# A change to a kernel

A Trainium2 kernel in Tile for eight cores. Each change is traced through the code before it is run; then its result is given, and at the end why.

## The reference

~~~python
import numpy as np
import jax
import jax.numpy as jnp
def _softmax(x, axis=-1):
    return jax.nn.softmax(x, axis=axis)
def _gelu(x):
    return jax.nn.gelu(x, approximate=True)
def _silu(x):
    return jax.nn.silu(x)
def _sigmoid(x):
    return jax.nn.sigmoid(x)
def _layernorm(x, axis=-1, eps=1e-05):
    m = jnp.mean(x, axis=axis, keepdims=True)
    v = jnp.var(x, axis=axis, keepdims=True)
    return (x - m) / jnp.sqrt(v + eps)
def _scatter_add(tgt, idx, src, axis=0):
    return tgt.at[idx].add(src)
def _segment_sum(src, seg, n):
    return jax.ops.segment_sum(src, seg, n)
kernel_name = 'mk_xattn_ffn_d1_seqx_r2_a8d380'
def setup_float32(seed: int=0):
    np.random.seed(seed)
    _w = jnp.asarray
    def _rec_inputs():
        import jax
        import jax.numpy as jnp
        _rk = jax.random.key(0)
        x = -0.000125 + 0.9999 * jax.random.normal(jax.random.fold_in(_rk, 1), (2, 1024, 2048), jnp.float32)
        _lenS = 1024 - jax.random.randint(jax.random.fold_in(_rk, 7), (2,), 0, max(1, 1024 // 4) + 1, jnp.int32)
        _lenS2 = 2048 - jax.random.randint(jax.random.fold_in(_rk, 8), (2,), 0, max(1, 2048 // 4) + 1, jnp.int32)
        _ctx_4096P = jax.random.normal(jax.random.fold_in(_rk, 11), (2, 16, 2048), jnp.float32)
        _ctx_4096c = jax.random.dirichlet(jax.random.fold_in(_rk, 511), 0.3 * jnp.ones((16,), jnp.float32), (2, 2048))
        _ctx_4096t = jnp.einsum('bsk,bkd->bsd', _ctx_4096c, _ctx_4096P)
        _ctx_4096t = _ctx_4096t * jax.lax.rsqrt(jnp.mean(jnp.square(_ctx_4096t)) + 1e-12) * 0.953939
        ctx_4096 = -5.72187e-05 + 0.999849 * (_ctx_4096t + 0.3 * jax.random.normal(jax.random.fold_in(_rk, 611), (2, 2048, 2048), jnp.float32))
        return (x, ctx_4096)
    x, ctx_4096 = _rec_inputs()
    def _L0_xattn_setup():
        import jax, jax.numpy as jnp
        import numpy as np
        QMIN = 0.0
        QMAX = 255.0
        def fake_quant(x, scale, zp):
            s = scale.reshape(())
            z = zp.reshape(())
            q = jnp.clip(jnp.round(x / s + z), QMIN, QMAX)
            return (q - z) * s
        key = jax.random.key(0)
        k1, k2 = jax.random.split(key)
        B, M, K, N = (4, 1024, 2048, 2048)
        x1 = jax.random.normal(k1, (B, M, K), dtype=jnp.float32)
        x2 = jax.random.normal(k2, (B, K, N), dtype=jnp.float32)
        x1_scale = jnp.full((1,), 8.0 / 255.0, dtype=jnp.float32)
        x1_zp = jnp.full((1,), 128.0, dtype=jnp.float32)
        x2_scale = jnp.full((1,), 8.0 / 255.0, dtype=jnp.float32)
        x2_zp = jnp.full((1,), 128.0, dtype=jnp.float32)
        return {'x1': x1, 'x2': x2, 'x1_scale': x1_scale, 'x1_zp': x1_zp, 'x2_scale': x2_scale, 'x2_zp': x2_zp}
    _L0_xattn_all = _L0_xattn_setup()
    _L0_xattn_in = {k: v for k, v in _L0_xattn_all.items() if k in ('x1_scale', 'x1_zp', 'x2_scale', 'x2_zp')}
    del _L0_xattn_all
    def _L0_ffn_setup():
        import jax, jax.numpy as jnp
        import numpy as np
        B, T, D_IN, D_OUT = (8, 1024, 2048, 2048)
        N_LORAS, RANK = (16, 32)
        SCALING = 1.0
        key = jax.random.key(0)
        ks = jax.random.split(key, 8)
        std = 1.0 / D_IN ** 0.5
        x = jax.random.normal(ks[0], (B, T, D_IN), dtype=jnp.float32)
        idx = jax.random.randint(ks[1], (B,), 0, N_LORAS)
        gate = jax.nn.one_hot(idx, N_LORAS, dtype=jnp.float32)
        kernel = jax.random.normal(ks[2], (D_IN, D_OUT), dtype=jnp.float32) * std
        bias = jnp.zeros((D_OUT,), dtype=jnp.float32)
        lora_A = jax.random.normal(ks[3], (N_LORAS, RANK, D_IN), dtype=jnp.float32) * std
        lora_B = jax.random.normal(ks[4], (N_LORAS, D_OUT, RANK), dtype=jnp.float32) * 0.01
        lora_A_shared = jax.random.normal(ks[5], (RANK, D_IN), dtype=jnp.float32) * std
        lora_B_shared = jax.random.normal(ks[6], (D_OUT, RANK), dtype=jnp.float32) * 0.01
        return {'x': x, 'gate': gate, 'kernel': kernel, 'bias': bias, 'lora_A': lora_A, 'lora_B': lora_B, 'lora_A_shared': lora_A_shared, 'lora_B_shared': lora_B_shared}
    _L0_ffn_all = _L0_ffn_setup()
    _L0_ffn_in = {k: v for k, v in _L0_ffn_all.items() if k in ('gate', 'kernel', 'bias', 'lora_A', 'lora_B', 'lora_A_shared', 'lora_B_shared')}
    del _L0_ffn_all
    return {'x': x, 'ctx_4096': ctx_4096, 'L0_xattn_x1_scale': _L0_xattn_in['x1_scale'], 'L0_xattn_x1_zp': _L0_xattn_in['x1_zp'], 'L0_xattn_x2_scale': _L0_xattn_in['x2_scale'], 'L0_xattn_x2_zp': _L0_xattn_in['x2_zp'], 'L0_ffn_gate': _L0_ffn_in['gate'], 'L0_ffn_kernel': _L0_ffn_in['kernel'], 'L0_ffn_bias': _L0_ffn_in['bias'], 'L0_ffn_lora_A': _L0_ffn_in['lora_A'], 'L0_ffn_lora_B': _L0_ffn_in['lora_B'], 'L0_ffn_lora_A_shared': _L0_ffn_in['lora_A_shared'], 'L0_ffn_lora_B_shared': _L0_ffn_in['lora_B_shared']}
def reference_float32(x, ctx_4096, L0_xattn_x1_scale, L0_xattn_x1_zp, L0_xattn_x2_scale, L0_xattn_x2_zp, L0_ffn_gate, L0_ffn_kernel, L0_ffn_bias, L0_ffn_lora_A, L0_ffn_lora_B, L0_ffn_lora_A_shared, L0_ffn_lora_B_shared):
    import jax
    import jax.numpy as jnp
    def _L0_xattn_ref(x1, x2, x1_scale, x1_zp, x2_scale, x2_zp):
        import jax, jax.numpy as jnp
        import numpy as np
        QMIN = 0.0
        QMAX = 255.0
        def fake_quant(x, scale, zp):
            s = scale.reshape(())
            z = zp.reshape(())
            q = jnp.clip(jnp.round(x / s + z), QMIN, QMAX)
            return (q - z) * s
        q1 = fake_quant(x1, x1_scale, x1_zp)
        q2 = fake_quant(x2, x2_scale, x2_zp)
        return jnp.matmul(q1, q2)
    def _L0_ffn_ref(x, gate, kernel, bias, lora_A, lora_B, lora_A_shared, lora_B_shared):
        import jax, jax.numpy as jnp
        import numpy as np
        B, T, D_IN, D_OUT = (8, 1024, 2048, 2048)
        N_LORAS, RANK = (16, 32)
        SCALING = 1.0
        base_out = jnp.matmul(x, kernel) + bias
        b = gate.shape[0]
        x_flat = x.reshape(b, -1, x.shape[-1])
        A_eff = jnp.einsum('bn,nri->bri', gate, lora_A)
        B_eff = jnp.einsum('bn,nor->bor', gate, lora_B)
        Ax = jnp.einsum('bri,bti->btr', A_eff, x_flat)
        delta_flat = jnp.einsum('bor,btr->bto', B_eff, Ax)
        Ax_s = jnp.einsum('ri,bti->btr', lora_A_shared, x_flat)
        delta_flat = delta_flat + jnp.einsum('or,btr->bto', lora_B_shared, Ax_s)
        delta = delta_flat.reshape(x.shape[:-1] + (kernel.shape[-1],))
        return base_out + (SCALING * delta).astype(base_out.dtype)
    x = x + _L0_xattn_ref(_layernorm(x, axis=-1), ctx_4096, L0_xattn_x1_scale, L0_xattn_x1_zp, L0_xattn_x2_scale, L0_xattn_x2_zp)
    x = x + _L0_ffn_ref(_layernorm(x, axis=-1), L0_ffn_gate, L0_ffn_kernel, L0_ffn_bias, L0_ffn_lora_A, L0_ffn_lora_B, L0_ffn_lora_A_shared, L0_ffn_lora_B_shared)
    return x
_drawn_inputs = setup_float32
def setup_float32(seed=0):
    import zlib
    import numpy as np
    out = dict(_drawn_inputs(seed))
    spreads = {'L0_ffn_bias': (0.0, 2.0)}
    factors = {'L0_ffn_gate': 8.0,
     'L0_ffn_lora_A': 8.0,
     'L0_ffn_lora_B': 8.0,
     'L0_ffn_lora_A_shared': 29.247,
     'L0_ffn_lora_B_shared': 29.643,
     'L0_ffn_kernel': 8.0}
    for name, (base, spread) in spreads.items():
        noise = np.random.default_rng([zlib.crc32(name.encode()), seed]).standard_normal(out[name].shape)
        drawn = base * np.exp(spread * noise) if base else spread * noise
        out[name] = jnp.asarray(drawn.astype(out[name].dtype))
    for name, factor in factors.items():
        out[name] = (out[name] * factor).astype(out[name].dtype)
    return out
def setup_inputs():
    return {k: jnp.asarray(v).astype(jnp.bfloat16) for k, v in setup_float32(0).items()}
def reference(**inputs):
    out = reference_float32(**{k: v.astype(jnp.float32) for k, v in inputs.items()})
    return jax.tree.map(lambda v: v.astype(jnp.bfloat16), out)
~~~

## The kernel

This version passes the check below.

~~~python
import concourse.bass as bass
from concourse import mybir
from concourse.libnrt import CoreAddress, logical_to_physical_core_id, get_dma_mask_from_physical
ALL = ("core_a", "core_b", "hbm")
F32 = mybir.dt.float32
F16 = mybir.dt.float16
BF16 = mybir.dt.bfloat16
OP = mybir.AluOpType
ACT = mybir.ActivationFunctionType
ENG = mybir.EngineType
PSUM = bass.MemoryType.PSUM
P = 128
D = 2048
KT = 16
NCH = 4
CH = 512
EPS = 1e-5
MAGIC = 1024.0
LAG = 1
NOUT = 14
def input_shard_spec():
    return {
        "x": ("core_a", ("core_b", "hbm"), None),
        "ctx_4096": ("core_a", None, None),
        "L0_ffn_lora_A": (None, None, ALL),
        "L0_ffn_lora_B": (None, ALL, None),
        "L0_ffn_lora_A_shared": (None, ALL),
        "L0_ffn_lora_B_shared": (ALL, None),
    }
def kernel(tc, ins, outs):
    nc = tc.nc
    x = ins["x"][:, :, :].rearrange("b (m p) d -> (b m) p d", p=P)
    ctx = ins["ctx_4096"][:, :, :].rearrange("b (k p) d -> (b k) p d", p=P)
    w = ins["L0_ffn_kernel"][:, :].rearrange("(k p) (n c) -> n p k c", p=P, c=CH)
    out = outs[0][:, :, :].rearrange("b s d -> (b s) d").rearrange("(r m p) d -> m p r d", m=2, p=P)
    is0 = nc.sync.partition_id() == 0
    groups = [list(range(8))]
    with (
        tc.tile_pool(name="const", bufs=1) as cst,
        tc.tile_pool(name="main", bufs=1) as big,
        tc.tile_pool(name="acc", bufs=6, space=PSUM) as accp,
        tc.tile_pool(name="tp", bufs=2, space=PSUM) as tpp,
        tc.manual_schedule(engines={ENG.PE, ENG.DVE, ENG.Activation, ENG.SP, ENG.Pool}),
    ):
        V, S, G, T = nc.vector, nc.scalar, nc.gpsimd, nc.tensor
        off = 0
        def at(shape, dt, name):
            nonlocal off
            n = {F32: 4, F16: 2, BF16: 2}[dt]
            for s in shape[1:]:
                n *= s
            t = big.tile(shape, dt, name=name, offset=off)
            off += (n + 31) // 32 * 32
            return t
        q2 = [at([P, D], F16, f"q2_{k}") for k in range(KT)]
        w_sb = [at([P, KT, CH], BF16, f"w_{n}") for n in range(NCH)]
        minoff = off
        qns = [at([P, D], F16, f"qn_{m}") for m in range(2)]
        q1t = at([P, KT, 2 * P], F16, "q1t")
        xs = [at([P, D], BF16, f"x_{m}") for m in range(2)]
        x1 = [at([P, D], F32, f"x1_{m}") for m in range(2)]
        hoff = off
        h = [at([P, D], BF16, f"h_{m}") for m in range(2)]
        ht = at([P, KT, 2 * P], BF16, "ht")
        off = hoff
        la = at([P, 4, 256], BF16, "la")
        gm = at([P, 4, 8, 32], BF16, "gm")
        lb = at([P, 1024], BF16, "lb")
        sbt = at([P, 8, 8, 8], BF16, "sbt")
        off = 0
        recv = at([P, 7, 2, D], BF16, "recv")
        sm = [at([P, 8, P], BF16, f"s{i}") for i in range(4)]
        off = minoff
        t1 = [at([P, 8, 256], BF16, f"t1_{p}") for p in range(2)]
        mine = [at([P, D], BF16, f"mine_{m}") for m in range(2)]
        t1.append(at([P, 8, 256], BF16, "t1_2"))
        def c_(shape, dt, name):
            return cst.tile(shape, dt, name=name)
        scrow = c_([1, 4], BF16, "scrow")
        gT = c_([16, 8], BF16, "gT")
        las = c_([32, 256], BF16, "las")
        lbs = c_([P, 2, 32], BF16, "lbs")
        aeff = c_([P, KT, 64], BF16, "aeff")
        baug = c_([65, D], BF16, "baug")
        for c0, c1 in ((0, 512), (512, 1024), (1024, 2048)):
            nc.sync.dma_start(out=xs[0][:, c0:c1], in_=x[0][:, c0:c1])
        for i, (q, k) in enumerate(((nc.scalar, "x1_scale"), (nc.scalar, "x1_zp"), (G, "x2_scale"), (G, "x2_zp"))):
            k = "L0_xattn_" + k
            q.dma_start(out=scrow[:, i : i + 1], in_=ins[k][:].unsqueeze(0))
        G.dma_start(out=gT[:], in_=ins["L0_ffn_gate"][:, :].rearrange("g n -> n g"))
        nc.sync.dma_start(out=q2[0][:].bitcast(BF16), in_=ctx[0])
        nc.sync.dma_start(out=xs[1][:], in_=x[1])
        nc.sync.dma_start(out=q2[1][:].bitcast(BF16), in_=ctx[1])
        nc.sync.dma_start(out=la[:], in_=ins["L0_ffn_lora_A"][:, :, :].rearrange("(c j) r i -> (j r) c i", c=4))
        nc.sync.dma_start(out=lb[:], in_=ins["L0_ffn_lora_B"][:, :, :].rearrange("n (oh ol) r -> (n oh) (ol r)", oh=8))
        nc.sync.dma_start(out=las[:], in_=ins["L0_ffn_lora_A_shared"][:, :])
        nc.sync.dma_start(out=lbs[:], in_=ins["L0_ffn_lora_B_shared"][:, :].rearrange("(t p) r -> p t r", p=P))
        for k in range(2, KT):
            nc.sync.dma_start(out=q2[k][:].bitcast(BF16), in_=ctx[k])
            if k == 4:
                nc.sync.dma_start(out=baug[64:65, :], in_=ins["L0_ffn_bias"][:].unsqueeze(0))
        for n in range(NCH):
            for q in range(4):
                nc.sync.dma_start(out=w_sb[n][:, 4 * q : 4 * q + 4, :], in_=w[n][:, 4 * q : 4 * q + 4, :])
        ones1 = c_([1, P], BF16, "ones1")
        G.memset(ones1[:], 1.0)
        idb = c_([P, P], BF16, "idb")
        id16 = c_([P, P], F16, "id16")
        for t in (idb, id16):
            G.memset(t[:], 1.0)
            G.affine_select(out=t[:], in_=t[:], compare_op=OP.is_equal, fill=0.0, base=0, pattern=[[-1, P]], channel_multiplier=1)
        ea = c_([16, 4, P], BF16, "ea")
        eav = ea[:].rearrange("n c p -> n (c p)")
        G.memset(eav, 1.0)
        G.affine_select(out=eav, in_=eav, compare_op=OP.is_ge, fill=0.0, base=0, pattern=[[1, 512]], channel_multiplier=-32)
        G.affine_select(out=eav, in_=eav, compare_op=OP.is_ge, fill=0.0, base=31, pattern=[[-1, 512]], channel_multiplier=32)
        eb = c_([16, P], BF16, "eb")
        G.memset(eb[:], 1.0)
        G.affine_select(out=eb[:], in_=eb[:], compare_op=OP.is_ge, fill=0.0, base=0, pattern=[[1, P]], channel_multiplier=-8)
        G.affine_select(out=eb[:], in_=eb[:], compare_op=OP.is_ge, fill=0.0, base=7, pattern=[[-1, P]], channel_multiplier=8)
        epst = c_([P, 1], F32, "epst")
        V.memset(epst[:], EPS)
        magt = c_([P, 1], F32, "magt")
        V.memset(magt[:], MAGIC)
        axt = [c_([65, P], BF16, f"axt{m}") for m in range(2)]
        for m in range(2):
            V.memset(axt[m][64:65, :], 1.0)
        dmy = c_([P, 1], F32, "dmy")
        S.activation(dmy[:], epst[:], ACT.Sqrt)
        d32f = c_([P, 32], F32, "d32f")
        d8f = c_([P, 8], F32, "d8f")
        i8 = c_([32, 8, 32], BF16, "i8")
        G.tensor_copy(i8[:], idb[0:32, 0:32].unsqueeze(1).broadcast_to([32, 8, 32]))
        psc = tpp.tile([P, 4], F32, name="tp")
        T.matmul(psc[:], ones1[:], scrow[:], start=True, stop=True)
        sf = c_([P, 4], F32, "sf")
        inv = c_([P, 4], F32, "inv")
        o12 = c_([P, 4], F32, "o12")
        inv1, inv2 = inv[:, 0:1], inv[:, 2:3]
        o1, o2 = o12[:, 1:2], o12[:, 3:4]
        def bn(st, src, n):
            V.bn_stats(st[:, n, :], src[:, n * CH : (n + 1) * CH])
        def stats(st, m, pre, between=None, scale=1.0, bias=None):
            mv = c_([P, 2], F32, f"{pre}mv{m}")
            V.bn_aggr(mv[:], st[:].rearrange("p n s -> p (n s)"))
            sd = c_([P, 1], F32, f"{pre}sd{m}")
            S.activation(sd[:], mv[:, 1:2], ACT.Sqrt, bias=epst[:] if bias is None else bias, scale=scale)
            if between:
                between()
            rstd = c_([P, 1], F32, f"{pre}rs{m}")
            V.reciprocal(rstd[:], sd[:])
            return mv, rstd
        a_st = [c_([P, NCH, 6], F32, f"ast{m}") for m in range(2)]
        b_st = [c_([P, NCH, 6], F32, f"bst{m}") for m in range(2)]
        bn(a_st[0], xs[0], 0)
        bn(a_st[0], xs[0], 1)
        V.reduce_sum(d32f[:], idb[:].rearrange("p (j r) -> p r j", r=32), axis=mybir.AxisListType.X)
        V.reduce_sum(d8f[:], idb[:].rearrange("p (j o) -> p o j", o=8), axis=mybir.AxisListType.X)
        bn(a_st[0], xs[0], 2)
        S.copy(sf[:], psc[:])
        S.activation(o12[:], psc[:], ACT.Identity, bias=magt[:])
        ssq = c_([P, 2], F32, "ssq")
        S.activation(ssq[:, 0:1], psc[:, 0:1], ACT.Square)
        S.activation(ssq[:, 1:2], psc[:, 0:1], ACT.Square, scale=EPS**0.5)
        bn(a_st[0], xs[0], 3)
        ss = c_([P, 1], F32, "ss")
        no1 = c_([P, 1], F32, "no1")
        nso2 = c_([P, 1], F32, "nso2")
        nD_o1 = c_([P, 1], F32, "nD_o1")
        G.tensor_scalar(no1[:], o1, -1.0, None, OP.mult)
        G.tensor_tensor(ss[:], sf[:, 0:1], sf[:, 2:3], OP.mult)
        G.tensor_scalar(nD_o1[:], o1, -float(D), None, OP.mult)
        G.tensor_scalar(nso2[:], o2, ss[:], -1.0, OP.mult, OP.mult)
        warm = accp.tile([P, P], F32, name="acc")
        def warm_up(n):
            for _ in range(n):
                T.matmul(warm[:], idb[:], idb[:], start=True, stop=True)
        warm_up(26)
        gmb = c_([P, 8, 8], BF16, "gmb")
        rep = c_([P, 5, 8], F32, "rep")
        def gate_mats():
            psr = tpp.tile([P, 5, 8], F32, name="tp")
            for c in range(4):
                T.matmul(psr[:, c, :], ea[:, c, :], gT[:], start=True, stop=True)
            T.matmul(psr[:, 4, :], eb[:], gT[:], start=True, stop=True)
            S.copy(rep[:], psr[:])
            warm_up(18)
            for c in range(4):
                G.tensor_tensor(gm[:, c], rep[:, c, :].unsqueeze(2).broadcast_to([P, 8, 32]), d32f[:].unsqueeze(1).broadcast_to([P, 8, 32]), OP.mult)
            G.tensor_tensor(gmb[:], rep[:, 4, :].unsqueeze(2).broadcast_to([P, 8, 8]), d8f[:].unsqueeze(1).broadcast_to([P, 8, 8]), OP.mult)
        H = D // 2
        rsums = [c_([P, 1], F32, f"rsum{m}") for m in range(2)]
        def clip(t):
            V.tensor_scalar(t, t, MAGIC, MAGIC + 255.0, OP.max, OP.min)
        def quant_x(m, mv, rstd):
            a = rstd
            nb = c_([P, 1], F32, f"qnb{m}")
            V.scalar_tensor_tensor(nb[:], mv[:, 0:1], a[:], o1, OP.mult, OP.subtract)
            h0, h1 = slice(0, H), slice(H, D)
            V.tensor_scalar(qns[m][:, h0], xs[m][:, h0], a[:], nb[:], OP.mult, OP.subtract)
            V.tensor_scalar(qns[m][:, h1], xs[m][:, h1], a[:], nb[:], OP.mult, OP.subtract)
            clip(qns[m][:, h0])
            clip(qns[m][:, h1])
        def xtrans(m, g, pool):
            tp = pool.tile([P, 4, P], F16, name="tp" if pool is tpp else "acc")
            for j in range(4):
                k = 4 * g + j
                T.transpose(tp[:, j, :], qns[m][:, k * P : (k + 1) * P], id16[:])
            return tp
        def xevac(m, g, tp, on_act):
            dst = q1t[:, 4 * g : 4 * g + 4, m * P : (m + 1) * P]
            if on_act:
                S.activation(dst, tp[:], ACT.Identity, bias=no1[:])
            else:
                V.tensor_scalar(dst, tp[:], o1, None, OP.subtract)
        def rowsum(m):
            S.activation(qns[m][:], qns[m][:], ACT.Copy, accum_out=rsums[m][:])
        def x1_init(m):
            ncor = c_([P, 1], F32, f"ncor{m}")
            G.tensor_scalar(ncor[:], rsums[m][:], nD_o1[:], nso2[:], OP.add, OP.mult)
            G.tensor_scalar(x1[m][:], xs[m][:], ncor[:], 1.0, OP.add, OP.mult)
        def quant_dve(k):
            V.tensor_scalar(q2[k][:], q2[k][:].bitcast(BF16), inv2, o2, OP.mult, OP.add)
        def quant_pool(k):
            G.tensor_scalar(q2[k][:], q2[k][:].bitcast(BF16), inv2, o2, OP.mult, OP.add)
        def quant_act(k):
            S.activation(q2[k][:], q2[k][:].bitcast(BF16), ACT.Identity, bias=o2, scale=inv2)
        acc0 = [accp.tile([P, CH], F32, name="acc") for n in range(NCH)]
        acc1 = {}
        def g1(ps, k, m, n):
            T.matmul(ps[:], q1t[:, k, m * P : (m + 1) * P], q2[k][:, n * CH : (n + 1) * CH], start=(k == 0), stop=(k == KT - 1))
        def g1row(k, m):
            for n in range(NCH if m == 0 else 2):
                g1(acc0[n] if m == 0 else acc1[n], k, m, n)
        def ctx0h1():
            gate_mats()
            V.reciprocal(inv[:], sf[:])
            V.tensor_scalar(q2[0][:, H:], q2[0][:, H:].bitcast(BF16), inv2, o2, OP.mult, OP.add)
        mv, rstd = stats(a_st[0], 0, "a", between=ctx0h1, scale=ssq[:, 0:1], bias=ssq[:, 1:2])
        S.activation(q2[0][:, :H], q2[0][:, :H].bitcast(BF16), ACT.Identity, bias=o2, scale=inv2)
        quant_x(0, mv, rstd)
        tps = [xtrans(0, g, tpp if g < 2 else accp) for g in range(4)]
        clip(q2[0][:, :H])
        xevac(0, 0, tps[0], True)
        clip(q2[0][:, H:])
        for g in range(1, 4):
            xevac(0, g, tps[g], True)
        quant_pool(1)
        g1row(0, 0)
        bn(a_st[1], xs[1], 0)
        bn(a_st[1], xs[1], 1)
        bn(a_st[1], xs[1], 2)
        bn(a_st[1], xs[1], 3)
        sa = c_([P, 8, 2, 64], BF16, "sa")
        sb = c_([64, 8, 256], BF16, "sb")
        psa = accp.tile([P, 2, 8, 32], F32, name="acc")
        psas = accp.tile([P, 2, 8, 32], F32, name="acc")
        psb = tpp.tile([P, 8, 8, 8], F32, name="tp")
        psbs = tpp.tile([32, 256], F32, name="tp")
        for it in range(2):
            for c in range(4):
                T.matmul(psa[:, it].rearrange("p g r -> p (g r)"), la[:, c, it * P : (it + 1) * P], gm[:, c].rearrange("p g r -> p (g r)"), start=(c == 0), stop=(c == 3))
        for ch in range(8):
            T.matmul(psb[:, ch].rearrange("p g o -> p (g o)"), lb[:, ch * P : (ch + 1) * P], gmb[:].rearrange("p g o -> p (g o)"), start=True, stop=True)
        for it in range(2):
            T.matmul(psas[:, it].rearrange("p g r -> p (g r)"), las[:, it * P : (it + 1) * P], i8[:].rearrange("q g r -> q (g r)"), start=True, stop=True)
        for t in range(2):
            T.matmul(psbs[:, t * P : (t + 1) * P], lbs[:, t, :], idb[:], start=True, stop=True)
        quant_pool(2)
        mv, rstd = stats(a_st[1], 1, "a", between=lambda: clip(q2[1][:]), scale=ssq[:, 0:1], bias=ssq[:, 1:2])
        S.copy(sa[:, :, :, 0:32], psa[:].rearrange("p t g r -> p g t r"))
        S.copy(sbt[:], psb[:])
        S.copy(sa[:, :, :, 32:64], psas[:].rearrange("p t g r -> p g t r"))
        S.copy(sb[32:64, 0, :], psbs[:])
        quant_x(1, mv, rstd)
        g1row(1, 0)
        sbv = sb[0:32].rearrange("r g (o c q) -> r c g o q", c=8, q=4)
        for q in range(4):
            G.tensor_copy(sbv[:, :, :, :, q], sbt[32 * q : 32 * q + 32])
        G.tensor_copy(sb[32:64, 1:8, :], sb[32:64, 0, :].unsqueeze(1).broadcast_to([32, 7, 256]))
        with tc.collective(replica_groups=groups, shared_outs=[aeff[:], baug[0:64, :]], sems=2) as cc:
            inc = cc.remote_dma_broadcast_einops(aeff[:].rearrange("p (s t) r -> p s (t r)", t=2), sa[:].rearrange("p g t r -> p g (t r)"), remote_sem=cc.sems[0], rearrange="R P S F -> S P R F")
            cc.wait_inc(cc.sems[0], inc, acquire=[aeff[:]])
            inc = cc.remote_dma_broadcast_einops(baug[0:64, :].rearrange("p (s f) -> p s f", s=8), sb[:], remote_sem=cc.sems[1], rearrange="R P S F -> S P R F")
            cc.wait_inc(cc.sems[1], inc, acquire=[baug[0:64, :]])
        tp0 = xtrans(1, 0, tpp)
        xevac(1, 0, tp0, True)
        tp1 = xtrans(1, 1, tpp)
        xevac(1, 1, tp1, False)
        clip(q2[2][:])
        tp0 = xtrans(1, 2, tpp)
        xevac(1, 2, tp0, True)
        tp1 = xtrans(1, 3, tpp)
        xevac(1, 3, tp1, False)
        quant_dve(3)
        acc1[0] = accp.tile([P, CH], F32, name="acc")
        acc1[1] = accp.tile([P, CH], F32, name="acc")
        g1row(0, 1)
        g1row(1, 1)
        m1k = 2
        for k in range(2, KT):
            if k > 3:
                if k % 2 == 0:
                    quant_act(k)
                else:
                    quant_dve(k)
            if k > 2:
                clip(q2[k][:])
            if k < NOUT:
                g1row(k, 0)
            if k < KT - 1:
                while m1k <= k * (KT - LAG) // KT:
                    g1row(m1k, 1)
                    m1k += 1
            if k == 8:
                rowsum(0)
                x1_init(0)
        rowsum(1)
        x1_init(1)
        for n in range(NCH):
            for k in range(NOUT, KT):
                g1(acc0[n], k, 0, n)
        def evac1(m, n, ps):
            sl = slice(n * CH, (n + 1) * CH)
            V.scalar_tensor_tensor(x1[m][:, sl], ps[:], ss[:], x1[m][:, sl], OP.mult, OP.add)
            bn(b_st[m], x1[m], n)
        def ln2(m):
            mv, rstd = stats(b_st[m], m, "b")
            nmr = c_([P, 1], F32, f"nmr{m}")
            V.scalar_tensor_tensor(nmr[:], mv[:, 0:1], -1.0, rstd[:], OP.mult, OP.mult)
            V.tensor_scalar(h[m][:, :H], x1[m][:, :H], mv[:, 0:1], rstd[:], OP.subtract, OP.mult)
            S.activation(h[m][:, H:], x1[m][:, H:], ACT.Identity, bias=nmr[:], scale=rstd[:])
        def htrans(m, g):
            tp = tpp.tile([P, 4, P], BF16, name="tp")
            for j in range(4):
                k = 4 * g + j
                T.transpose(tp[:, j, :], h[m][:, k * P : (k + 1) * P], idb[:])
            S.copy(ht[:, 4 * g : 4 * g + 4, m * P : (m + 1) * P], tp[:])
        def lora_a1(m):
            ps = tpp.tile([P, 64], F32, name="tp")
            for k in range(KT):
                T.matmul(ps[:], ht[:, k, m * P : (m + 1) * P], aeff[:, k, :], start=(k == 0), stop=(k == KT - 1))
            ax = c_([P, 64], BF16, f"ax{m}")
            S.copy(ax[:], ps[:])
            return ax
        def lora_a2(m, ax):
            tp = tpp.tile([64, P], BF16, name="tp")
            T.transpose(tp[:], ax[:], idb[:])
            V.tensor_copy(axt[m][0:64, :], tp[:])
        def wb(p, i, j):
            return w_sb[p][:, 8 * i : 8 * i + 8, 256 * j : 256 * j + 256]
        def ab(m, i):
            return ht[:, 8 * i : 8 * i + 8, m * P : (m + 1) * P]
        def sub(o, a, b, eng=V):
            eng.tensor_tensor(o, a, b, OP.subtract)
        def ta(p, eng=V):
            sub(t1[p][:], wb(p, 0, 1), wb(p, 0, 0), eng)
        def t3(p, eng=V):
            sub(wb(p, 0, 1), wb(p, 1, 1), wb(p, 0, 1), eng)
        def t2(p):
            sub(wb(p, 0, 0), wb(p, 1, 1), t1[p][:])
        def t4(p):
            sub(wb(p, 1, 0), wb(p, 1, 0), wb(p, 0, 0))
        def prod(ps, lhs, rhs, start, stop, hooks={}):
            for k in range(8):
                if k in hooks:
                    hooks[k]()
                T.matmul(ps[:], lhs[:, k], rhs[:, k], start=(start and k == 0), stop=(stop and k == 7), skip_group_check=True)
        def aug(ps, m, c0, c1):
            T.matmul(ps[:], axt[m][:], baug[:, c0:c1], start=False, stop=True, skip_group_check=True)
        def addx(m, c0, ps):
            V.tensor_tensor(x1[m][:, c0 : c0 + 256], ps[:], x1[m][:, c0 : c0 + 256], OP.add)
        def fin(m, c0, c1, ps):
            V.tensor_tensor(mine[m][:, c0:c1], ps[:], x1[m][:, c0:c1], OP.add)
        def half(name="acc"):
            return accp.tile([P, 256], F32, name=name)
        chunks = []
        pA = {}
        def first(p, h1={}, h2={}):
            c0 = p * CH
            pA[p] = half()
            prod(pA[p], ab(0, 0), wb(p, 0, 0), True, True, h1)
            addx(0, c0, pA[p])
            b = half()
            prod(b, ab(0, 1), wb(p, 1, 0), True, False, h2)
            chunks.append((0, slice(c0, c0 + 256), 0, P))
            def c11():
                aug(b, 0, c0, c0 + 256)
                fin(0, c0, c0 + 256, b)
            return c11
        def second(p, ha=lambda: None, hb=lambda: None):
            c0, c1, c2 = p * CH, p * CH + 256, p * CH + CH
            a, c = pA[p], half()
            prod(c, sm[0], t1[p], True, True)
            addx(1, c1, c)
            prod(a, sm[1], wb(p, 0, 0), False, True)
            addx(0, c1, a)
            ha()
            prod(c, sm[3], wb(p, 1, 1), False, False)
            aug(c, 0, c1, c2)
            fin(0, c1, c2, c)
            chunks.append((0, slice(c1, c2), 0, P))
            prod(a, sm[2], wb(p, 0, 1), False, True)
            addx(1, c0, a)
            hb()
            d = half()
            def a_out():
                aug(a, 1, c1, c2)
                fin(1, c1, c2, a)
            prod(d, ab(1, 1), wb(p, 1, 0), True, False, {7: a_out})
            aug(d, 1, c0, c1)
            fin(1, c0, c1, d)
            chunks.append((1, slice(c1, c2), 0, P))
            chunks.append((1, slice(c0, c1), 0, P))
        def g2(m, c0, c1, hooks={}):
            n = c0 // CH
            ps = accp.tile([P, c1 - c0], F32, name="acc")
            lo, hi = c0 - n * CH, c1 - n * CH
            for k in range(KT):
                if k in hooks:
                    hooks[k]()
                T.matmul(ps[:], ht[:, k, m * P : (m + 1) * P], w_sb[n][:, k, lo:hi], start=(k == 0), stop=False)
            T.matmul(ps[:], axt[m][:], baug[:, c0:c1], start=False, stop=True)
            fin(m, c0, c1, ps)
            chunks.append((m, slice(c0, c1), 0, P))
        for p in range(2):
            ta(p, G)
            t3(p, G)
        for n in range(NCH):
            evac1(0, n, acc0[n])
        ln2(0)
        for n in range(2):
            for k in range(m1k, KT):
                g1(acc1[n], k, 1, n)
            evac1(1, n, acc1[n])
        for n in range(2, 4):
            ps = accp.tile([P, CH], F32, name="acc")
            for k in range(KT):
                g1(ps, k, 1, n)
                if n == 3 and k % 4 == 2:
                    htrans(0, k // 4)
            evac1(1, n, ps)
        ax = lora_a1(0)
        ln2(1)
        c11 = first(0, {}, {0: lambda: lora_a2(0, ax)})
        t2(0)
        first(1, {4: lambda: htrans(1, 0), 6: c11}, {0: lambda: htrans(1, 1), 4: lambda: htrans(1, 2)})()
        sub(sm[2][:], ab(0, 0), ab(1, 0))
        t4(0)
        first(2, {0: lambda: htrans(1, 3)})()
        V.tensor_tensor(sm[0][:], ab(1, 0), ab(1, 1), OP.add)
        sub(sm[1][:], sm[0][:], ab(0, 0))
        sub(sm[3][:], ab(0, 1), sm[1][:])
        ax1 = lora_a1(1)
        t2(1)
        ta(2)
        g2(0, 1536, 1792, {4: lambda: lora_a2(1, ax1)})
        t3(2)
        g2(0, 1792, 2048)
        second(0, lambda: t4(1), lambda: t2(2))
        second(1, lambda: t4(2))
        second(2)
        g2(1, 1536, 1792)
        g2(1, 1792, 2048)
        m, sl, _, _ = chunks.pop()
        chunks += [(m, sl, 0, 64), (m, sl, 64, P)]
        with tc.collective(replica_groups=groups, shared_outs=[recv[:]], sems=len(chunks)) as cc:
            for arm in tc.SwitchCoreId([ENG.Pool], n=128):
                rank = arm.logical % 8
                base = arm.logical - rank
                tphys = logical_to_physical_core_id(base)
                tgt = CoreAddress.from_physical(tphys)
                if rank == 0:
                    cc.wait_entry_barrier(synchronizes=[recv[:]])
                    inc = 0
                    for r in range(1, 8):
                        inc += bin(get_dma_mask_from_physical(logical_to_physical_core_id(base + r), tphys)).count("1")
                    for i, (m, sl, p0, p1) in enumerate(chunks):
                        cc.wait_inc(cc.sems[i], inc, acquire=[recv[p0:p1, :, m, sl]])
                else:
                    mask = get_dma_mask_from_physical(arm.pa.phys, tphys)
                    for i, (m, sl, p0, p1) in enumerate(chunks):
                        cc.remote_dma(recv[p0:p1, rank - 1, m, sl], mine[m][p0:p1, sl], remote_sem=cc.sems[i], pid=tgt.pnc, routing_id=tgt.rid, dma_engine_mask=mask)
        for i, (m, sl, p0, p1) in enumerate(chunks):
            if p0 == 0:
                nc.sync.dma_start(out=out[m][:, 0, sl], in_=mine[m][:, sl], cond=is0)
            nc.sync.dma_start(out=out[m][p0:p1, 1:8, sl], in_=recv[p0:p1, :, m, sl], cond=is0)
~~~

## The check

Each version is built for the chip and then run in the instruction-level simulator with its race detector on. The run must end, and the outputs must be finite and agree with the reference within bounds. A version can fail by a data race, a semaphore race, a deadlock, NaN or inf, wrong values, a read of memory that it has not written, or a refusal by the build. The simulator fills memory that was never written with NaN and refuses most reads of bytes that still belong to an earlier tile. Tile gives a tile its slot at its first write; tiles of one tag take their slots in the order in which the code first writes them, while other ready work may be reordered; a deadlock over slots is found when the kernel is built.

## Change 1, to the kernel above

~~~diff
--- before.py
+++ after.py
@@ -52,7 +52,8 @@
             t = big.tile(shape, dt, name=name, offset=off)
             off += (n + 31) // 32 * 32
             return t
-        q2 = [at([P, D], F16, f"q2_{k}") for k in range(KT)]
+        q2a = at([P, KT, D], F16, "q2a")
+        q2 = [q2a[:, k, :] for k in range(KT)]
         w_sb = [at([P, KT, CH], BF16, f"w_{n}") for n in range(NCH)]
         minoff = off
         qns = [at([P, D], F16, f"qn_{m}") for m in range(2)]
@@ -62,6 +63,9 @@
         hoff = off
         h = [at([P, D], BF16, f"h_{m}") for m in range(2)]
         ht = at([P, KT, 2 * P], BF16, "ht")
+        off = hoff
+        gs = [at([P, 8, P], F16, f"gs{i}") for i in range(4)]
+        gt1 = at([P, 8, 256], F16, "gt1")
         off = hoff
         la = at([P, 4, 256], BF16, "la")
         gm = at([P, 4, 8, 32], BF16, "gm")
@@ -225,13 +229,41 @@
             G.tensor_scalar(q2[k][:], q2[k][:].bitcast(BF16), inv2, o2, OP.mult, OP.add)
         def quant_act(k):
             S.activation(q2[k][:], q2[k][:].bitcast(BF16), ACT.Identity, bias=o2, scale=inv2)
-        acc0 = [accp.tile([P, CH], F32, name="acc") for n in range(NCH)]
+        acc0 = [accp.tile([P, CH], F32, name="acc") for n in range(3)]
+        gA = accp.tile([P, 256], F32, name="acc")
+        gB = None
+        C3 = 3 * CH
+        C4 = C3 + 256
         acc1 = {}
         def g1(ps, k, m, n):
             T.matmul(ps[:], q1t[:, k, m * P : (m + 1) * P], q2[k][:, n * CH : (n + 1) * CH], start=(k == 0), stop=(k == KT - 1))
+        def gab(k):
+            T.matmul((gB if k % 2 else gA)[:], q1t[:, k, 0:P], q2[k][:, C3:C4], start=(k < 2), stop=(k >= KT - 2), skip_group_check=True)
         def g1row(k, m):
-            for n in range(NCH if m == 0 else 2):
+            for n in range(3 if m == 0 else 2):
                 g1(acc0[n] if m == 0 else acc1[n], k, m, n)
+            if m == 0:
+                gab(k)
+        qv = q1t[:].rearrange("p (a e) c -> p e a c", e=2)
+        kv = q2a[:].rearrange("p (a e) c -> p e a c", e=2)
+        def ga(m, e):
+            return qv[:, e, :, m * P : (m + 1) * P]
+        def gb(e, j, a0=0, a1=8):
+            return kv[:, e, a0:a1, C3 + 256 * j : C3 + 256 * j + 256]
+        def gt13(a0, a1, eng):
+            eng.tensor_tensor(gt1[:, a0:a1], gb(0, 1, a0, a1), gb(0, 0, a0, a1), OP.subtract)
+            eng.tensor_tensor(gb(0, 1, a0, a1), gb(1, 1, a0, a1), gb(0, 1, a0, a1), OP.subtract)
+        def gt2(a0, a1):
+            V.tensor_tensor(gb(0, 0, a0, a1), gb(1, 1, a0, a1), gt1[:, a0:a1], OP.subtract)
+        def gt4(a0, a1):
+            V.tensor_tensor(gb(1, 0, a0, a1), gb(1, 0, a0, a1), gb(0, 0, a0, a1), OP.subtract)
+        def gprod(ps, lhs, rhs, start, hooks={}):
+            for a in range(8):
+                if a in hooks:
+                    hooks[a]()
+                T.matmul(ps[:], lhs[:, a], rhs[:, a], start=(start and a == 0), stop=(a == 7), skip_group_check=True)
+        def gadd(m, c0, ps):
+            V.scalar_tensor_tensor(x1[m][:, c0 : c0 + 256], ps[:], ss[:], x1[m][:, c0 : c0 + 256], OP.mult, OP.add)
         def ctx0h1():
             gate_mats()
             V.reciprocal(inv[:], sf[:])
@@ -273,6 +305,7 @@
         S.copy(sa[:, :, :, 32:64], psas[:].rearrange("p t g r -> p g t r"))
         S.copy(sb[32:64, 0, :], psbs[:])
         quant_x(1, mv, rstd)
+        gB = tpp.tile([P, 256], F32, name="tp")
         g1row(1, 0)
         sbv = sb[0:32].rearrange("r g (o c q) -> r c g o q", c=8, q=4)
         for q in range(4):
@@ -315,11 +348,33 @@
             if k == 8:
                 rowsum(0)
                 x1_init(0)
+                V.tensor_tensor(gs[0][:], ga(1, 0), ga(1, 1), OP.add)
+                gt13(0, 4, G)
+            if k == 9:
+                V.tensor_tensor(gs[1][:], gs[0][:], ga(0, 0), OP.subtract)
+            if k == 10:
+                V.tensor_tensor(gs[2][:], ga(0, 0), ga(1, 0), OP.subtract)
+            if k == 12:
+                V.tensor_tensor(gs[3][:], ga(0, 1), gs[1][:], OP.subtract)
+                gt13(4, 6, G)
+            if k == 13:
+                gt2(0, 4)
+            if k == 14:
+                gt4(0, 4)
         rowsum(1)
         x1_init(1)
-        for n in range(NCH):
+        for k in range(NOUT, KT):
+            gab(k)
+        for n in range(3):
             for k in range(NOUT, KT):
                 g1(acc0[n], k, 0, n)
+        gt2(4, 6)
+        gt4(4, 6)
+        gt13(6, 8, V)
+        gadd(0, C3, gA)
+        gt2(6, 8)
+        gadd(0, C3, gB)
+        gt4(6, 8)
         def evac1(m, n, ps):
             sl = slice(n * CH, (n + 1) * CH)
             V.scalar_tensor_tensor(x1[m][:, sl], ps[:], ss[:], x1[m][:, sl], OP.mult, OP.add)
@@ -426,20 +481,36 @@
         for p in range(2):
             ta(p, G)
             t3(p, G)
-        for n in range(NCH):
+        for n in range(3):
             evac1(0, n, acc0[n])
-        ln2(0)
+        for p in range(2):
+            ta(p, G)
+            t3(p, G)
         for n in range(2):
             for k in range(m1k, KT):
                 g1(acc1[n], k, 1, n)
+        gC = half()
+        gprod(gC, gs[0], gt1, True)
+        gadd(1, C4, gC)
+        gprod(gA, gs[1], gb(0, 0), False)
+        gadd(0, C4, gA)
+        gprod(gC, gs[3], gb(1, 1), False)
+        gadd(0, C4, gC)
+        bn(b_st[0], x1[0], 3)
+        ln2(0)
+        ps = accp.tile([P, CH], F32, name="acc")
+        for k in range(KT):
+            g1(ps, k, 1, 2)
+        for n in range(2):
             evac1(1, n, acc1[n])
-        for n in range(2, 4):
-            ps = accp.tile([P, CH], F32, name="acc")
-            for k in range(KT):
-                g1(ps, k, 1, n)
-                if n == 3 and k % 4 == 2:
-                    htrans(0, k // 4)
-            evac1(1, n, ps)
+        evac1(1, 2, ps)
+        gprod(gA, gs[2], gb(0, 1), False, {0: lambda: htrans(0, 0), 4: lambda: htrans(0, 1)})
+        gadd(1, C3, gA)
+        gadd(1, C4, gA)
+        gD = half()
+        gprod(gD, ga(1, 1), gb(1, 0), True, {0: lambda: htrans(0, 2), 4: lambda: htrans(0, 3)})
+        gadd(1, C3, gD)
+        bn(b_st[1], x1[1], 3)
         ax = lora_a1(0)
         ln2(1)
         c11 = first(0, {}, {0: lambda: lora_a2(0, ax)})
~~~

### Trace

1. The hunks in order.
- `q2` becomes sixteen slices `q2a[:, k, :]` of one F16 tile at offset 0, with the same 65536 bytes per partition.
- `gs[0..3]` (2048 B each) and `gt1` (4096 B) go at `hoff`, over `h`, the first half of `ht`, and `la`, `gm`, `lb`, `sbt`.
- `acc0` shrinks to three tiles. `gA` (tag `acc`) and `gB` (tag `tp`) take columns 1536:1792 for even and odd k. Helpers `gab`, `gt13`, `gt2`, `gt4`, `gprod`, `gadd` arrive.
- `gB` is created before `g1row(1, 0)`.
- The k loop gains operand sums at k = 8, 9, 10, 12, 13, 14. After it come `gab(14)`, `gab(15)`, the last transforms and two `gadd`.
- The tail of the first product is rewritten with `gC`, `gA`, `gD`, and a second `for p in range(2): ta(p, G); t3(p, G)` is added after `evac1(0, n, ...)`.

2. Does `q2a` break the overlays at offset 0? `recv` is 7*2*2048*2 = 57344 B and the four `sm` tiles are 8192 B, together 65536 B, exactly `q2a`. `sm[2]` is first written by `sub(sm[2][:], ...)` after `first(1)`. The last read of `q2a` is `gprod(gD, ga(1, 1), gb(1, 0), ...)`, written earlier, so the release precedes the write. Each slice is filled by `nc.sync.dma_start(out=q2[k][:].bitcast(BF16), in_=ctx[k])` before its quantisation.

3. Do `gs` and `gt1` meet `h` and `ht` too early? With offsets from `hoff`: `gs[0]`, `gs[1]` occupy 0:4096 = `h[0]`; `gs[2]`, `gs[3]` occupy 4096:8192 = `h[1]`; `gt1` occupies 8192:12288, the start of `ht`. `ln2(0)` writes `h[0]` after the `gs[0]`, `gs[1]` and `gs[3]` products. `htrans(0, 0)` writes `ht` inside the `gs[2]` product, when `gt1` had its last read in `gprod(gC, gs[0], gt1, True)`. `ln2(1)` writes `h[1]` after `gprod(gA, gs[2], ...)`. The gate tiles `la`, `gm`, `lb`, `sbt` end long before k = 8. The releases run forward in program order.

4. Slots of `acc` and `tp`. During the loop `acc` holds `acc0[0..2]`, `gA`, `acc1[0]`, `acc1[1]`: six of six. `gC` needs one, freed by `evac1(0, n, acc0[n])`, which waits only for work already issued. `ps` and `gD` then find free slots. In `tp`, `gB` takes one of two slots from k = 1 until `gadd(0, C3, gB)`. The `xtrans(1, g, tpp)` calls then share the other slot, and each is evacuated by `xevac` before the next is written. No cycle appears. `gB` is assigned in the enclosing function before `gab(1)`, so the closure sees the tile.

5. Accumulation flags. `gab(0)` starts `gA`, `gab(1)` starts `gB`; `stop=(k >= KT - 2)` at 14 and 15. Each is padded to a bank of its own, so one group's start does not clear another's bits, as the Trainium skill's PSUM page requires. Later `gprod(gA, ..., False)` has start false and adds onto the set bits. `gC` starts with True and continues with False.

6. In-place transforms of `q2a`. At k = 8, `gt13(0, 4, G)` reads k = 0..7, all quantised and clipped. It writes even rows at C4:2048, which no `gab` (C3:C4) and no `g1` (columns below 1536) reads. At k = 13, `gt2(0, 4)` overwrites C3:C4 of rows 0, 2, 4, 6 after `gab` of those rows was issued. At k = 12, `gt13(4, 6, G)` reads rows 8..11. The last `gt2(6, 8)` and `gt4(6, 8)` follow `gab(14)` and `gab(15)`. Tile orders these write-after-read pairs. Operands are SBUF for Pool; `gadd` on Vector has only one PSUM tensor.

7. Values of this new product. `gs[0]` = A21+A22, `gs[1]` = `gs[0]`-A11, `gs[2]` = A11-A21, `gs[3]` = A12-`gs[1]`; T1 = B12-B11, T3 = B22-B12, T2 = B22-T1, T4 = B21-T2. The B entries are integers in 1024..1279, so T2 lies in 769..1534 and T4 in about -510..510, all exact in F16. `gA`+`gB` gives C11. C12 receives `gA` after S2T2 plus `gC` after S4B22. C22 gets S1T1 and `gA`; C21 gets `gA` and `gD`. This is right.

8. Now the weight transform. The context loop `ta(p, G)` / `t3(p, G)` stays before the `evac1` loop, and the added lines run it again. Is the second pass harmless? `ta` is `sub(t1[p][:], wb(p, 0, 1), wb(p, 0, 0), eng)` and `t3` is `sub(wb(p, 0, 1), wb(p, 1, 1), wb(p, 0, 1), eng)`, which is in place.
   - First pass: t1 = W12-W11; the W12 slot becomes W22-W12.
   - Second pass: t1 = (W22-W12)-W11; the W12 slot becomes W22-(W22-W12) = W12, the original.
   So for p = 0 and p = 1 both `t1[p]` and `wb(p, 0, 1)` are wrong when `second(p)` reads them. Nothing between reloads `w_sb`. Pool accesses are ordered by Tile, so this is deterministic, not a race.

9. Do the errors cancel? Let e = W22-2W12. Then T1' = T1+e, T3' = T3-e; `t2(p)` gives T2' = T2-e and `t4(p)` gives T4' = T4+e. C12 gains (S1-S2)e = A11·e. C22 gains (S1-S2-S3)e = A21·e. C21 gains (A22-S2-S3)e = 0. So 512 of the 2048 columns (256:512 and 768:1024) are wrong for both row blocks. C11 is untouched.

10. Size. The kernel weights have spread 8/sqrt(2048) = 0.177, so e has about 0.177*sqrt(5) = 0.40. Over 1024 normalised inputs the error has spread about 12.7. The output, dominated by the low-rank term (about 64*0.64*sqrt(32) = 231), has spread near 240. The error is about 5 % of that in a quarter of the columns, larger than the whole base product (about 8) and far above bf16 rounding of under 0.4 %. The exact bounds are not printed, which leaves a small doubt.

11. Memory of the repeated pass: `t1[0]`, `t1[1]` lie over `qns`, last read by `rowsum(1)`, issued earlier. The second pass only rewrites the same tiles before `t2(0)`. No race or unwritten read comes from it.

12. Weighing: layout, slots, ordering and the new first-product algebra close. The one certain fault is the repeated `ta`/`t3` loop, present on every schedule. The forecast is a run that ends with finite but wrong outputs in columns 256:512 and 768:1024.

Verdict before the run: it gives wrong values (chance of passing: 4 in 100).

### Result

The version gave wrong values.

~~~text
AssertionError: relative error 2.667473e-02 > 2e-2
assert 0.02667472559265949 < 0.02
~~~

## Trying a fix

Step 8 names the fault, and steps 9 and 10 size it: about 5 % error in a quarter of the columns is about 0.0265 overall, close to the message's 0.02667 against 0.02. One `ta`/`t3` pass must remain; the added one keeps the change's placement.

~~~diff
--- before.py
+++ after.py
@@ -479,7 +479,4 @@
             fin(m, c0, c1, ps)
             chunks.append((m, slice(c0, c1), 0, P))
-        for p in range(2):
-            ta(p, G)
-            t3(p, G)
         for n in range(3):
             evac1(0, n, acc0[n])
~~~

With one pass, `t1[p]` is W12-W11 and `wb(p, 0, 1)` is W22-W12 when `second(p)` and `t2(p)` use them, so the term e vanishes. The `evac1` loop puts nothing on Pool, so its queue keeps the same order with one pass fewer; no tile or slot is added. The first product's integer sums stay exact in F16. A second fault hidden under the same error figure remains possible but unlikely. Chance of passing: 94 in 100.

The patched version passed the check.

The run confirms that one pass is enough: the patched version passes the bound of 2e-2; it was not run on a chip. The patch cures the fault, because the weight operands change back to the right values. It gives up nothing of the change and adds no order. Which columns were wrong stays unmeasured. `ta(2)` and `t3(2)` are called once each, so no other place needs mending.

## Why change 1 failed

The rule that decides the case comes from the code: `t3` overwrites the W12 slot that both it and `ta` read, so a second pass for the same `p` starts from changed data and leaves wrong operands. The kernel before the change had one `ta(p, G)` / `t3(p, G)` loop for p = 0 and 1, and nothing else in the code guards these lines; Tile orders a second pass behind the first but does not make it harmless. A chip would be harmed too, because the printed arithmetic yields wrong operands on any schedule; not run there.

The trace in hindsight. Steps 8 and 9 decided the case and hold: running `ta` and `t3` twice by hand gives the wrong operands, and the algebra stands when recomputed. Step 10 left one doubt, "The exact bounds are not printed"; the message settled it, and the size estimated there fits. The pass of the patched version, which drops only the repeated pass, bears the cause out. The message gives one overall number, so the named columns rest on the code, likely but not shown by a run.

To carry over. When a change moves or re-adds a loop of in-place transforms, check that the old copy is gone, and run the transform as many times as the code calls it to see what the later products read.
